# Raw-engine cross-attention kernel: two key branches, split float32r projections, staged prologue and a five-engine software pipeline

A Trainium2 kernel in raw Bass, reviewed for correctness before it was run.

## The reference

~~~python
import numpy as np
import jax
import jax.numpy as jnp
def _softmax(x, axis=-1):
    return jax.nn.softmax(x, axis=axis)
def _gelu(x):
    return jax.nn.gelu(x, approximate=True)
def _silu(x):
    return jax.nn.silu(x)
def _sigmoid(x):
    return jax.nn.sigmoid(x)
def _layernorm(x, axis=-1, eps=1e-05):
    m = jnp.mean(x, axis=axis, keepdims=True)
    v = jnp.var(x, axis=axis, keepdims=True)
    return (x - m) / jnp.sqrt(v + eps)
def _scatter_add(tgt, idx, src, axis=0):
    return tgt.at[idx].add(src)
def _segment_sum(src, seg, n):
    return jax.ops.segment_sum(src, seg, n)
kernel_name = 'mk_xattn_seq_d1_seqx_r2_e184a8'
def setup_inputs(seed: int=0):
    np.random.seed(seed)
    _w = jnp.asarray
    def _rec_inputs():
        import jax
        import jax.numpy as jnp
        _rk = jax.random.key(seed)
        x = -0.0001108 + 0.9999 * jax.random.normal(jax.random.fold_in(_rk, 1), (2, 2048, 640), jnp.float32)
        _lenS = 2048 - jax.random.randint(jax.random.fold_in(_rk, 7), (2,), 0, max(1, 2048 // 4) + 1, jnp.int32)
        _lenS2 = 154 - jax.random.randint(jax.random.fold_in(_rk, 8), (2,), 0, max(1, 154 // 4) + 1, jnp.int32)
        _ctx_2048P = jax.random.normal(jax.random.fold_in(_rk, 11), (2, 16, 1024), jnp.float32)
        _ctx_2048c = jax.random.dirichlet(jax.random.fold_in(_rk, 511), 0.3 * jnp.ones((16,), jnp.float32), (2, 154))
        _ctx_2048t = jnp.einsum('bsk,bkd->bsd', _ctx_2048c, _ctx_2048P)
        _ctx_2048t = _ctx_2048t * jax.lax.rsqrt(jnp.mean(jnp.square(_ctx_2048t)) + 1e-12) * 0.953939
        ctx_2048 = -0.000395056 + 1.00006 * (_ctx_2048t + 0.3 * jax.random.normal(jax.random.fold_in(_rk, 611), (2, 154, 1024), jnp.float32))
        return (x, ctx_2048)
    x, ctx_2048 = _rec_inputs()
    def _L0_xattn_setup():
        import jax, jax.numpy as jnp
        import numpy as np
        NUM_HEADS = 20
        TEXT_LEN = 77
        IP_SCALE = 1.0
        def _attend(q, k, v, sm_scale):
            scores = jnp.einsum('bhsd,bhld->bhsl', q, k) * sm_scale
            probs = jax.nn.softmax(scores, axis=-1)
            return jnp.einsum('bhsl,bhld->bhsd', probs, v)
        def _split_heads(x, h):
            b, s, c = x.shape
            return x.reshape(b, s, h, c // h).transpose(0, 2, 1, 3)
        def _merge_heads(x):
            b, h, s, d = x.shape
            return x.transpose(0, 2, 1, 3).reshape(b, s, h * d)
        key = jax.random.key(seed)
        ks = jax.random.split(key, 8)
        B, S, C, CC, L = (8, 2048, 640, 1024, TEXT_LEN + 4)
        sd_q = 1.0 / np.sqrt(C)
        sd_kv = 1.0 / np.sqrt(CC)
        return {'hidden_states': jax.random.normal(ks[0], (B, S, C), jnp.float32), 'encoder_hidden_states': jax.random.normal(ks[1], (B, L, CC), jnp.float32), 'Wq': jax.random.normal(ks[2], (C, C), jnp.float32) * sd_q, 'Wk': jax.random.normal(ks[3], (C, CC), jnp.float32) * sd_kv, 'Wv': jax.random.normal(ks[4], (C, CC), jnp.float32) * sd_kv, 'Wk_ip': jax.random.normal(ks[5], (C, CC), jnp.float32) * sd_kv, 'Wv_ip': jax.random.normal(ks[6], (C, CC), jnp.float32) * sd_kv, 'Wo': jax.random.normal(ks[7], (C, C), jnp.float32) * sd_q, 'bo': jnp.zeros((C,), jnp.float32)}
    _L0_xattn_all = _L0_xattn_setup()
    _L0_xattn_in = {k: v for k, v in _L0_xattn_all.items() if k in ('Wq', 'Wk', 'Wv', 'Wk_ip', 'Wv_ip', 'Wo', 'bo')}
    del _L0_xattn_all
    return {'x': x, 'ctx_2048': ctx_2048, 'L0_xattn_Wq': _L0_xattn_in['Wq'], 'L0_xattn_Wk': _L0_xattn_in['Wk'], 'L0_xattn_Wv': _L0_xattn_in['Wv'], 'L0_xattn_Wk_ip': _L0_xattn_in['Wk_ip'], 'L0_xattn_Wv_ip': _L0_xattn_in['Wv_ip'], 'L0_xattn_Wo': _L0_xattn_in['Wo'], 'L0_xattn_bo': _L0_xattn_in['bo']}
def reference(x, ctx_2048, L0_xattn_Wq, L0_xattn_Wk, L0_xattn_Wv, L0_xattn_Wk_ip, L0_xattn_Wv_ip, L0_xattn_Wo, L0_xattn_bo):
    import jax
    import jax.numpy as jnp
    def _L0_xattn_ref(hidden_states, encoder_hidden_states, Wq, Wk, Wv, Wk_ip, Wv_ip, Wo, bo):
        import jax, jax.numpy as jnp
        import numpy as np
        NUM_HEADS = 20
        TEXT_LEN = 77
        IP_SCALE = 1.0
        def _attend(q, k, v, sm_scale):
            scores = jnp.einsum('bhsd,bhld->bhsl', q, k) * sm_scale
            probs = jax.nn.softmax(scores, axis=-1)
            return jnp.einsum('bhsl,bhld->bhsd', probs, v)
        def _split_heads(x, h):
            b, s, c = x.shape
            return x.reshape(b, s, h, c // h).transpose(0, 2, 1, 3)
        def _merge_heads(x):
            b, h, s, d = x.shape
            return x.transpose(0, 2, 1, 3).reshape(b, s, h * d)
        residual = hidden_states
        B, S, C = hidden_states.shape
        H = NUM_HEADS
        D = C // H
        sm_scale = 1.0 / jnp.sqrt(jnp.asarray(D, hidden_states.dtype))
        text = encoder_hidden_states[:, :TEXT_LEN, :]
        ip = encoder_hidden_states[:, TEXT_LEN:, :]
        q = _split_heads(hidden_states @ Wq.T, H)
        k = _split_heads(text @ Wk.T, H)
        v = _split_heads(text @ Wv.T, H)
        out_text = _merge_heads(_attend(q, k, v, sm_scale))
        k_ip = _split_heads(ip @ Wk_ip.T, H)
        v_ip = _split_heads(ip @ Wv_ip.T, H)
        out_ip = _merge_heads(_attend(q, k_ip, v_ip, sm_scale))
        out = out_text + IP_SCALE * out_ip
        out = out @ Wo.T + bo
        return out + residual
    x = _L0_xattn_ref(x, ctx_2048, L0_xattn_Wq, L0_xattn_Wk, L0_xattn_Wv, L0_xattn_Wk_ip, L0_xattn_Wv_ip, L0_xattn_Wo, L0_xattn_bo)
    return x
_drawn_inputs = setup_inputs
def setup_inputs(seed=0):
    import zlib
    import numpy as np
    out = dict(_drawn_inputs(seed))
    spreads = {'L0_xattn_bo': (0.0, 0.1)}
    factors = {}
    for name, (base, spread) in spreads.items():
        noise = np.random.default_rng([zlib.crc32(name.encode()), seed]).standard_normal(out[name].shape)
        drawn = base * np.exp(spread * noise) if base else spread * noise
        out[name] = jnp.asarray(drawn.astype(out[name].dtype))
    for name, factor in factors.items():
        out[name] = (out[name] * factor).astype(out[name].dtype)
    return out
~~~

## The kernel

A first version; none has passed the check yet.

The kernel computes both cross-attention branches, the output projection, bias and residual for 16 tiles of 256 tokens, on five hand-synchronised engines. The q and output projections use three float32r passes over high and low parts, and scores fold the high/low products and the max shift into one 98-row contraction. K and V are projected once in a prologue, where ScalarE and VectorE share the PSUM evacuation. The steady loop then overlaps the scores of one unit with the max search of the next and the output projection of the previous tile.

~~~python
from contextlib import ExitStack
import numpy as np
import concourse.bass as bass
from concourse import mybir
ACT = mybir.ActivationFunctionType
ALU = mybir.AluOpType
AXIS = mybir.AxisListType
F32 = mybir.dt.float32
F32R = mybir.dt.float32r
P = 128
BATCHES, SEQ, C, CTX_C = 2, 2048, 640, 1024
HEADS, KEYS, BRANCHES = 20, 77, 2
D = C // HEADS
SCALE = float(np.float32(1.0) / np.sqrt(np.float32(D)))
GROUP = P // D
GROUPS = C // P
CTX_CHUNKS = CTX_C // P
N = 256
SUB = N // P
TILES = BATCHES * SEQ // N
STEPS = TILES // BATCHES
UNITS = TILES * GROUPS
BLK = GROUP * KEYS
SHIFT_ROW = 3 * D
STACK = SHIFT_ROW + BRANCHES
MAXES = SUB * BRANCHES
A_ITEMS = MAXES + 1
X_ITEMS = 2 * GROUPS
V_COLS = C // 2
DMA = 16
class Unit:
    def __init__(self, t, c):
        carry, c = divmod(c, GROUPS * BATCHES)
        self.t, self.c = t + carry, c
        self.batch, self.g = divmod(c, GROUPS)
        self.slot = c % 2
        self.fixed = isinstance(self.t, int)
    def plus(self, k):
        return Unit(self.t, self.c + k)
    def tile_plus(self, k):
        return Unit(self.t, self.c - self.g + k * GROUPS)
    def number(self, scale=1, plus=0):
        return self.t * (GROUPS * BATCHES * scale) + (self.c * scale + plus)
    def tile(self, scale=1, plus=0):
        return self.t * (BATCHES * scale) + (self.batch * scale + plus)
    def uses_of_slot(self, scale=1):
        return self.t * (GROUPS * BATCHES // 2 * scale) + (self.c // 2 + 1) * scale
    def exists(self):
        return not self.fixed or 0 <= self.t < STEPS
def wait(eng, sem, value):
    if not isinstance(value, int) or value > 0:
        eng.wait_ge(sem, value)
def wait_all(eng, *waits):
    waits = [(sem, value if isinstance(value, int) else eng.snap(value)) for sem, value in waits]
    for sem, value in waits:
        wait(eng, sem, value)
def build(nc, x_d, ctx_d, wq_d, wk_d, wv_d, wo_d, bo_d, out_d):
    with ExitStack() as stack:
        def sbuf(name, shape, dt=F32, scope=stack):
            return scope.enter_context(nc.sbuf_tensor(name, shape, dt))
        def psum(name):
            return stack.enter_context(nc.psum_tensor(name, [P, 512], F32))
        def sem(name):
            return stack.enter_context(nc.semaphore(name))
        wq_hi = sbuf("wq_hi", [P, GROUPS, C], F32R)
        wq_lo = sbuf("wq_lo", [P, GROUPS, C], F32R)
        wo_hi = sbuf("wo_hi", [P, GROUPS, C], F32R)
        wo_lo = sbuf("wo_lo", [P, GROUPS, C], F32R)
        k_stack = sbuf("k_stack", [P, BRANCHES, HEADS, BATCHES, KEYS], F32R)
        k_diag = sbuf("k_diag", [P, BRANCHES, GROUPS, BATCHES, GROUP, KEYS], F32R)
        v = sbuf("v", [P, BRANCHES, BATCHES, C])
        bo = sbuf("bo", [P, GROUPS])
        ident = sbuf("ident", [P, P])
        sum_first = sbuf("sum_first", [P, D])
        sum_one = sbuf("sum_one", [P, 2 * D])
        spread = sbuf("spread", [P, BRANCHES * GROUPS, GROUP, D], F32R)
        x_raw = sbuf("x_raw", [P, GROUPS, N])
        x_hi = sbuf("x_hi", [P, BATCHES, GROUPS, N], F32R)
        x_lo = sbuf("x_lo", [P, BATCHES, GROUPS, N], F32R)
        q_hi = sbuf("q_hi", [P, 2, N], F32R)
        q_stack = sbuf("q_stack", [P, 2, GROUP, N], F32R)
        row_max = sbuf("row_max", [P, 2, SUB, BRANCHES * GROUP])
        max_rows = sbuf("max_rows", [BRANCHES * GROUP, 2, N], F32R)
        stage = [sbuf(f"stage{i}", [P, CTX_CHUNKS * C]) for i in range(2)]
        probs = stage[0][:, 0:GROUP * BRANCHES * N].rearrange("p (j n) -> p j n", j=GROUP)
        scaled = stage[0][:, GROUP * BRANCHES * N:][:, 0:2 * BRANCHES * N].rearrange("p (s n) -> p s n", s=2)
        pv_sb = stage[1][:, 0:GROUPS * BRANCHES * N].rearrange("p (g n) -> p g n", g=GROUPS)
        attn = stage[1][:, GROUPS * BRANCHES * N:][:, 0:GROUPS * N].rearrange("p (g n) -> p g n", g=GROUPS)
        res = stage[1][:, GROUPS * (BRANCHES + 1) * N:][:, 0:GROUPS * N].rearrange("p (g n) -> p g n", g=GROUPS)
        with ExitStack() as before:
            ctx = sbuf("ctx", [P, CTX_CHUNKS, BRANCHES, BATCHES, KEYS], scope=before)
        attn_hi = sbuf("attn_hi", [P, GROUPS, N], F32R)
        attn_lo = sbuf("attn_lo", [P, GROUPS, N], F32R)
        inv = sbuf("inv", [P, N])
        inv_hi = sbuf("inv_hi", [P, N], F32R)
        inv_lo = sbuf("inv_lo", [P, N], F32R)
        q_ps = psum("q_ps")
        x_ps = psum("x_ps")
        a_ps = [psum("a_ps0"), psum("a_ps1")]
        b_ps = [psum("b_ps0"), psum("b_ps1")]
        pv_ps = psum("pv_ps")
        sum_ps = psum("sum_ps")
        x_loaded = sem("x_loaded")
        wq_loaded = sem("wq_loaded")
        ctx_loaded = sem("ctx_loaded")
        bo_loaded = sem("bo_loaded")
        wk_loaded = [sem(f"wk_loaded{br}") for br in range(BRANCHES)]
        wv_loaded = [sem(f"wv_loaded{br}") for br in range(BRANCHES)]
        wo_loaded = sem("wo_loaded")
        wq_hi_done, wq_lo_done = sem("wq_hi_done"), sem("wq_lo_done")
        wo_hi_done, wo_lo_done = sem("wo_hi_done"), sem("wo_lo_done")
        zeroed = sem("zeroed")
        consts = sem("consts")
        shift_done = sem("shift_done")
        k_acc = sem("k_acc")
        k_hi_done = sem("k_hi_done")
        k_lo_done = sem("k_lo_done")
        k_copied = sem("k_copied")
        v_acc, v_done = sem("v_acc"), sem("v_done")
        probs_zeroed = sem("probs_zeroed")
        x_hi_done, x_lo_done = sem("x_hi_done"), sem("x_lo_done")
        q_acc = sem("q_acc")
        q_hi_done = sem("q_hi_done")
        q_top_done = sem("q_top_done")
        q_low_done = sem("q_low_done")
        a_ready, a_drained = sem("a_ready"), sem("a_drained")
        max_in = [sem(f"max_in{s}") for s in range(2)]
        b_ready, b_drained = sem("b_ready"), sem("b_drained")
        pv_ready = sem("pv_ready")
        pv_drained = sem("pv_drained")
        inv_done = sem("inv_done")
        x_ready, x_drained = sem("x_ready"), sem("x_drained")
        attn_done = sem("attn_done")
        attn_hi_done, attn_lo_done = sem("attn_hi_done"), sem("attn_lo_done")
        res_loaded = sem("res_loaded")
        stored = sem("stored")
        INV_STEPS = 3
        K_ITEMS = BRANCHES * GROUPS
        V_ITEMS = BRANCHES * BATCHES * (C // V_COLS)
        block = stack.enter_context(nc.Block())
        def stages(emit):
            def pair(t):
                for c in range(GROUPS * BATCHES):
                    emit(Unit(t, c))
            pair(0)
            with emit.engine.Fori(1, STEPS - 1) as t:
                pair(t)
            pair(STEPS - 1)
            for c in range(GROUPS):
                emit(Unit(STEPS, c))
        @block.sync
        def _(sp):
            sp.dma_start(x_raw[:], x_d[0, 0]).then_inc(x_loaded, DMA)
            sp.dma_start(stage[0][:, 0:GROUPS * C], wq_d).then_inc(wq_loaded, DMA)
            sp.dma_start(ctx[:], ctx_d).then_inc(ctx_loaded, DMA)
            sp.dma_start(stage[1][:], wk_d[0]).then_inc(wk_loaded[0], DMA)
            sp.dma_start(bo[:], bo_d).then_inc(bo_loaded, DMA)
            sp.wait_ge(wq_hi_done, 1)
            sp.wait_ge(wq_lo_done, 1)
            sp.dma_start(stage[0][:], wk_d[1]).then_inc(wk_loaded[1], DMA)
            sp.wait_ge(x_hi_done, 1)
            sp.wait_ge(x_lo_done, 1)
            sp.dma_start(x_raw[:], x_d[0, 1]).then_inc(x_loaded, DMA)
            sp.wait_ge(k_acc, GROUPS)
            sp.dma_start(stage[1][:], wv_d[0]).then_inc(wv_loaded[0], DMA)
            sp.wait_ge(k_acc, K_ITEMS)
            sp.dma_start(stage[0][:], wv_d[1]).then_inc(wv_loaded[1], DMA)
            sp.wait_ge(v_acc, V_ITEMS // 2)
            sp.dma_start(stage[1][:, 0:GROUPS * C], wo_d).then_inc(wo_loaded, DMA)
            def maxima(u):
                wait_all(sp, (a_drained, u.number(A_ITEMS, A_ITEMS)),
                         (b_ready, u.number(GROUP, -GROUP)))
                for br in range(BRANCHES):
                    sp.dma_start(q_stack[SHIFT_ROW + br:SHIFT_ROW + br + 1, u.slot].bitcast(F32),
                                 max_rows[br * GROUP:(br + 1) * GROUP, u.slot, :].bitcast(F32)).then_inc(max_in[u.slot], DMA)
            def store(u, m):
                wait(sp, x_drained, u.tile(X_ITEMS, GROUPS + m + 1))
                sp.dma_start(out_d[u.t, u.batch, :, m, :], res[:, m, :]).then_inc(stored, DMA)
            def emit(u):
                before, ahead = u.tile_plus(-1), u.tile_plus(2)
                if u.g == 0 and u.tile_plus(-2).exists():
                    for m in range(GROUPS - 2, GROUPS):
                        store(u.tile_plus(-2), m)
                if u.g == 1:
                    if before.exists():
                        wait(sp, stored, before.tile(GROUPS * DMA))
                        if before.fixed and before.number() == 0:
                            sp.wait_ge(wo_hi_done, 1)
                            sp.wait_ge(wo_lo_done, 1)
                        sp.dma_start(res[:], x_d[before.t, before.batch]).then_inc(res_loaded, DMA)
                    if ahead.exists() and u.exists():
                        wait_all(sp, (x_hi_done, u.tile(1, 2)),
                                 (x_lo_done, u.tile(1, 2)))
                        sp.dma_start(x_raw[:], x_d[ahead.t, ahead.batch]).then_inc(x_loaded, DMA)
                if u.g >= 2 and before.exists():
                    store(before, u.g - 2)
                if u.exists() and u.plus(1).exists():
                    maxima(u.plus(1))
            maxima(Unit(0, 0))
            emit.engine = sp
            stages(emit)
            last = Unit(STEPS - 1, GROUPS)
            for m in range(GROUPS - 2, GROUPS):
                store(last, m)
            sp.wait_ge(stored, TILES * GROUPS * DMA)
        @block.gpsimd
        def _(pool):
            nc.gpsimd.memset(ident[:], 0.0).then_inc(consts, 1)
            pool.wait_ge(consts, 1)
            nc.gpsimd.affine_select(out=ident[:], in_=ident[:], compare_op=ALU.not_equal, fill=1.0, base=0,
                                    pattern=[[-1, P]], channel_multiplier=1).then_inc(consts, 1)
            nc.gpsimd.memset(sum_one[:], 0.0).then_inc(consts, 1)
            nc.gpsimd.memset(sum_first[:], 1.0).then_inc(consts, 1)
            pool.wait_ge(consts, 4)
            nc.gpsimd.memset(sum_one[:, D - 1:D], 1.0).then_inc(consts, 1)
            nc.gpsimd.memset(sum_first[:, 1:BRANCHES * GROUPS], 0.0).then_inc(consts, 1)
            nc.gpsimd.memset(k_diag[:, 1].bitcast(F32), 0.0).then_inc(zeroed, 1)
            nc.gpsimd.memset(spread[:].bitcast(F32), 0.0).then_inc(consts, 1)
            pool.wait_ge(consts, 7)
            nc.gpsimd.affine_select(out=spread[:], in_=spread[:], compare_op=ALU.not_equal, fill=1.0, base=0,
                                    pattern=[[-1, BRANCHES * GROUPS], [-D, GROUP], [0, D]],
                                    channel_multiplier=1).then_inc(consts, 1)
            def split_x(u):
                wait(pool, x_hi_done, u.tile(1, 1))
                nc.gpsimd.tensor_tensor(x_lo[:, u.batch], x_raw[:], x_hi[:, u.batch].bitcast(F32),
                                        ALU.subtract).then_inc(x_lo_done, 1)
            def add_branches(u):
                n = u.tile(X_ITEMS, u.g + 1)
                wait(pool, x_drained, n)
                s = u.slot
                nc.gpsimd.tensor_tensor(attn[:, u.g, :], scaled[:, s, 0:N], scaled[:, s, N:2 * N],
                                        ALU.add).then_inc(attn_done, 1)
            def attn_low(u):
                wait(pool, attn_hi_done, u.number(1, 1))
                nc.gpsimd.tensor_tensor(attn_lo[:, u.g, :], attn[:, u.g, :], attn_hi[:, u.g, :].bitcast(F32),
                                        ALU.subtract).then_inc(attn_lo_done, 1)
            def emit(u):
                before, ahead = u.tile_plus(-1), u.tile_plus(1)
                if u.g == 0 and before.exists():
                    for g in range(GROUPS):
                        add_branches(before.plus(g))
                        if g:
                            attn_low(before.plus(g - 1))
                    attn_low(before.plus(GROUPS - 1))
                if u.g == 1 and ahead.exists():
                    split_x(ahead)
            split_x(Unit(0, 0))
            emit.engine = pool
            stages(emit)
        @block.scalar
        def _(act):
            act.wait_ge(x_loaded, DMA)
            nc.scalar.activation(x_hi[:, 0], x_raw[:], ACT.Copy).then_inc(x_hi_done, 1)
            act.wait_ge(wq_loaded, DMA)
            nc.scalar.activation(wq_hi[:], stage[0][:, 0:GROUPS * C].rearrange("p (k c) -> p k c", k=GROUPS),
                                 ACT.Copy).then_inc(wq_hi_done, 1)
            def q_high(u):
                wait(act, q_acc, u.number(1, 1))
                wait(act, a_ready, u.number(A_ITEMS, -A_ITEMS))
                nc.scalar.activation(q_hi[:, u.slot, :], q_ps[:, 0:N], ACT.Copy).then_inc(q_hi_done, 1)
            def q_top(u, heads):
                wait(act, b_ready, u.number(GROUP, -GROUP))
                for j in heads:
                    done = nc.scalar.activation(q_stack[0:D, u.slot, j, :], q_ps[j * D:(j + 1) * D, 0:N], ACT.Copy)
                    if j == GROUP - 1:
                        done.then_inc(q_top_done, 1)
            def exp(u, j):
                wait(act, b_ready, u.number(GROUP, j + 1))
                if j == 0:
                    wait(act, pv_ready, u.number())
                nc.scalar.activation(probs[0:KEYS, j, :], b_ps[j % 2][0:KEYS, :], ACT.Exp).then_inc(b_drained, 1)
            def keep_pv(u):
                wait(act, pv_ready, u.number(1, 1))
                wait(act, x_drained, u.tile(X_ITEMS, u.g + 1 - X_ITEMS))
                nc.scalar.activation(pv_sb[:, u.g, :], pv_ps[:], ACT.Copy).then_inc(pv_drained, 1)
            def split_x(u):
                wait(act, x_loaded, u.tile(DMA, DMA))
                wait(act, q_acc, u.number(1, -GROUPS))
                nc.scalar.activation(x_hi[:, u.batch], x_raw[:], ACT.Copy).then_inc(x_hi_done, 1)
            def attn_high(u):
                wait(act, attn_done, u.number(1, 1))
                nc.scalar.activation(attn_hi[:, u.g, :], attn[:, u.g, :], ACT.Copy).then_inc(attn_hi_done, 1)
            def emit(u):
                before, ahead, nxt = u.tile_plus(-1), u.tile_plus(1), u.plus(1)
                move_q = u.exists() and nxt.exists()
                if move_q:
                    q_high(nxt)
                if u.exists():
                    exp(u, 0)
                    exp(u, 1)
                if move_q:
                    q_top(nxt, range(0, 2))
                if u.exists():
                    exp(u, 2)
                if move_q:
                    q_top(nxt, range(2, GROUP))
                if u.exists():
                    exp(u, 3)
                ends = u.g == 0 and before.exists()
                if ends:
                    attn_high(before)
                    attn_high(before.plus(1))
                if u.exists():
                    keep_pv(u)
                if ends:
                    for g in range(2, GROUPS):
                        attn_high(before.plus(g))
                if u.g == 1 and ahead.exists():
                    split_x(ahead)
            act.wait_ge(zeroed, 2)
            for item in range(K_ITEMS):
                br, g = divmod(item, GROUPS)
                act.wait_ge(k_acc, item + 1)
                for j in range(GROUP):
                    rows = slice(j * D, (j + 1) * D)
                    done = nc.scalar.activation(
                        k_diag[rows, br, g, :, j, :],
                        a_ps[item % 2][rows, 0:BATCHES * KEYS].rearrange("p (b n) -> p b n", b=BATCHES),
                        ACT.Copy, scale=SCALE)
                done.then_inc(k_hi_done, 1)
                act.wait_ge(k_hi_done, item + 1)
                for j in range(GROUP):
                    nc.scalar.activation(k_stack[0:D, br, g * GROUP + j], k_diag[j * D:(j + 1) * D, br, g, :, j, :],
                                         ACT.Copy).then_inc(k_copied, 1)
                if item == 0:
                    q_high(Unit(0, 0))
                    q_top(Unit(0, 0), range(GROUP))
            for item in range(0, V_ITEMS, 2):
                br, b, half = item // 4, item // 2 % 2, item % 2
                act.wait_ge(v_acc, item + 1)
                nc.scalar.activation(v[0:KEYS, br, b, half * V_COLS:(half + 1) * V_COLS],
                                     b_ps[half][0:KEYS, 0:V_COLS], ACT.Copy).then_inc(v_done, 1)
            act.wait_ge(wo_loaded, DMA)
            nc.scalar.activation(wo_hi[:], stage[1][:, 0:GROUPS * C].rearrange("p (k c) -> p k c", k=GROUPS),
                                 ACT.Copy).then_inc(wo_hi_done, 1)
            act.wait_ge(probs_zeroed, 1)
            act.wait_ge(wo_lo_done, 1)
            emit.engine = act
            stages(emit)
        @block.vector
        def _(dve):
            nc.vector.memset(k_diag[:, 0].bitcast(F32), 0.0).then_inc(zeroed, 1)
            nc.vector.memset(k_stack[SHIFT_ROW:STACK].bitcast(F32), 1.0).then_inc(shift_done, 1)
            nc.vector.memset(v[64:P], 0.0).then_inc(v_done, 1)
            dve.wait_ge(wq_hi_done, 1)
            nc.vector.tensor_tensor(wq_lo[:], stage[0][:, 0:GROUPS * C].rearrange("p (k c) -> p k c", k=GROUPS),
                                    wq_hi[:].bitcast(F32), ALU.subtract).then_inc(wq_lo_done, 1)
            dve.wait_ge(consts, 2)
            dve.wait_ge(shift_done, 1)
            for br in range(BRANCHES):
                pick = ident[SHIFT_ROW:STACK, SHIFT_ROW + br:SHIFT_ROW + br + 1]
                nc.vector.tensor_scalar(k_stack[SHIFT_ROW:STACK, br], k_stack[SHIFT_ROW:STACK, br].bitcast(F32),
                                        pick, -1.0, ALU.mult, ALU.mult).then_inc(shift_done, 1)
            def q_low(u, heads):
                wait(dve, q_hi_done, u.number(1, 1))
                wait(dve, b_ready, u.number(GROUP, -GROUP))
                for j in heads:
                    rows = slice(j * D, (j + 1) * D)
                    nc.vector.tensor_tensor(q_stack[D:2 * D, u.slot, j, :], q_ps[rows, 0:N],
                                            q_hi[rows, u.slot, :].bitcast(F32), ALU.subtract)
                    done = nc.vector.tensor_copy(q_stack[2 * D:3 * D, u.slot, j, :], q_hi[rows, u.slot, :].bitcast(F32))
                    if j == GROUP - 1:
                        done.then_inc(q_low_done, 1)
            def max_piece(u, k):
                item = u.number(A_ITEMS, k)
                sub, br = divmod(k, BRANCHES)
                wait(dve, a_ready, u.number(A_ITEMS, k + 1))
                bank = a_ps[(u.c * A_ITEMS + k) % 2]
                nc.vector.tensor_reduce(row_max[:, u.slot, sub, br * GROUP:(br + 1) * GROUP],
                                        bank[:, 0:BLK].rearrange("p (j n) -> p j n", j=GROUP), AXIS.X,
                                        ALU.max).then_inc(a_drained, 1)
            def max_turned(u):
                wait(dve, a_ready, u.number(A_ITEMS, A_ITEMS))
                wait(dve, max_in[u.slot], u.uses_of_slot(BRANCHES * DMA) - BRANCHES * DMA)
                nc.vector.tensor_copy(max_rows[:, u.slot, :],
                                      a_ps[(u.c * A_ITEMS + MAXES) % 2][0:BRANCHES * GROUP, 0:N]).then_inc(a_drained, 1)
            def invert_sums(u):
                wait(dve, pv_ready, u.number(1, 1))
                wait(dve, x_ready, u.tile(X_ITEMS, GROUPS - X_ITEMS))
                nc.vector.reciprocal(inv[:], sum_ps[:, 0:N]).then_inc(inv_done, 1)
                wait(dve, inv_done, u.tile(INV_STEPS, 1))
                nc.vector.tensor_copy(inv_hi[:], inv[:]).then_inc(inv_done, 1)
                wait(dve, inv_done, u.tile(INV_STEPS, 2))
                nc.vector.tensor_tensor(inv_lo[:], inv[:], inv_hi[:].bitcast(F32), ALU.subtract).then_inc(inv_done, 1)
            def normalise(u):
                wait(dve, x_ready, u.tile(X_ITEMS, u.g + 1))
                wait(dve, pv_drained, u.number(1, 1))
                wait(dve, attn_done, u.number(1, -1))
                nc.vector.tensor_tensor(scaled[:, u.slot, :], x_ps[:], pv_sb[:, u.g, :],
                                        ALU.mult).then_inc(x_drained, 1)
            def finish(u, m):
                wait(dve, x_ready, u.tile(X_ITEMS, GROUPS + m + 1))
                if m == 0:
                    wait(dve, res_loaded, u.tile(DMA, DMA))
                nc.vector.scalar_tensor_tensor(out=res[:, m, :], in0=x_ps[:, 0:N], scalar=bo[:, m:m + 1],
                                               in1=res[:, m, :], op0=ALU.add, op1=ALU.add).then_inc(x_drained, 1)
            def emit(u):
                before, nxt = u.tile_plus(-1), u.plus(1)
                drains = []
                if before.exists():
                    if u.g == 0:
                        drains = [lambda g=g: normalise(before.plus(g)) for g in range(GROUPS)]
                    elif u.g < GROUPS - 1:
                        drains = [lambda: finish(before, u.g - 1)]
                    else:
                        drains = [lambda m=m: finish(before, m) for m in range(GROUPS - 2, GROUPS)]
                find = u.exists() and nxt.exists()
                order = [("max", 0), ("max", 1), ("low", 0), ("max", 2), ("low", 1), ("max", 3), ("turn", 0),
                         ("low", 2), ("low", 3)]
                at = {0: [0, 3, 5, 6, 7], GROUPS - 1: [5, 7]}.get(u.g, [6])
                for n, (what, k) in enumerate(order):
                    for d, place in zip(drains, at):
                        if place == n:
                            d()
                    if find and what == "max":
                        max_piece(nxt, k)
                    if find and what == "turn":
                        max_turned(nxt)
                    if find and what == "low":
                        q_low(nxt, [k])
                if u.exists() and u.g == GROUPS - 1:
                    invert_sums(u)
            for item in range(K_ITEMS):
                br, g = divmod(item, GROUPS)
                dve.wait_ge(k_hi_done, item + 1)
                for j in range(GROUP):
                    rows = slice(j * D, (j + 1) * D)
                    done = nc.vector.scalar_tensor_tensor(
                        out=k_stack[2 * D:3 * D, br, g * GROUP + j],
                        in0=a_ps[item % 2][rows, 0:BATCHES * KEYS].rearrange("p (b n) -> p b n", b=BATCHES),
                        scalar=SCALE, in1=k_diag[rows, br, g, :, j, :].bitcast(F32), op0=ALU.mult, op1=ALU.subtract)
                done.then_inc(k_lo_done, 1)
                for j in range(GROUP):
                    nc.vector.tensor_copy(k_stack[D:2 * D, br, g * GROUP + j],
                                          k_diag[j * D:(j + 1) * D, br, g, :, j, :].bitcast(F32)).then_inc(k_copied, 1)
                if item == 0:
                    q_low(Unit(0, 0), range(GROUP))
            for k in range(MAXES):
                max_piece(Unit(0, 0), k)
            max_turned(Unit(0, 0))
            dve.wait_ge(v_done, 1)
            for item in range(1, V_ITEMS, 2):
                br, b, half = item // 4, item // 2 % 2, item % 2
                dve.wait_ge(v_acc, item + 1)
                nc.vector.tensor_copy(v[0:KEYS, br, b, half * V_COLS:(half + 1) * V_COLS],
                                      b_ps[half][0:KEYS, 0:V_COLS]).then_inc(v_done, 1)
            nc.vector.memset(probs[64:P], 0.0).then_inc(probs_zeroed, 1)
            dve.wait_ge(wo_hi_done, 1)
            nc.vector.tensor_tensor(wo_lo[:], stage[1][:, 0:GROUPS * C].rearrange("p (k c) -> p k c", k=GROUPS),
                                    wo_hi[:].bitcast(F32), ALU.subtract).then_inc(wo_lo_done, 1)
            dve.wait_ge(bo_loaded, DMA)
            emit.engine = dve
            stages(emit)
        @block.tensor
        def _(pe):
            def three_pass(out, hi, lo, moving_hi, moving_lo):
                steps = [(w, m, k) for w, m in ((hi, moving_hi), (lo, moving_hi), (hi, moving_lo)) for k in range(GROUPS)]
                for n, (w, m, k) in enumerate(steps):
                    yield lambda w=w, m=m, k=k, n=n: nc.tensor.matmul(
                        out, w(k), m(k), start=(n == 0), stop=(n == len(steps) - 1), skip_group_check=True)
            def project_q(u):
                if u.g == 0:
                    wait(pe, x_hi_done, u.tile(1, 1))
                    wait(pe, x_lo_done, u.tile(1, 1))
                wait(pe, q_top_done, u.number())
                wait(pe, q_low_done, u.number())
                cols = slice(u.g * P, (u.g + 1) * P)
                for step in three_pass(q_ps[:, 0:N], lambda k: wq_hi[:, k, cols], lambda k: wq_lo[:, k, cols],
                                       lambda k: x_hi[:, u.batch, k, :], lambda k: x_lo[:, u.batch, k, :]):
                    done = step()
                done.then_inc(q_acc, 1)
            def max_scores(u, k):
                sub, br = divmod(k, BRANCHES)
                if k == 0:
                    wait(pe, q_hi_done, u.number(1, 1))
                wait(pe, a_drained, u.number(A_ITEMS, k - 1))
                nc.tensor.matmul(a_ps[(u.c * A_ITEMS + k) % 2][:, 0:BLK], q_hi[:, u.slot, sub * P:(sub + 1) * P],
                                 k_diag[:, br, u.g, u.batch].rearrange("p j n -> p (j n)"),
                                 start=True, stop=True).then_inc(a_ready, 1)
            def turn_maxima(u):
                wait(pe, a_drained, u.number(A_ITEMS, MAXES))
                for sub in range(SUB):
                    done = nc.tensor.transpose(
                        a_ps[(u.c * A_ITEMS + MAXES) % 2][0:BRANCHES * GROUP, sub * P:(sub + 1) * P],
                        row_max[:, u.slot, sub, :], ident[:])
                done.then_inc(a_ready, 1)
            def scores(u, j):
                if j == 0:
                    wait(pe, q_top_done, u.number(1, 1))
                    wait(pe, q_low_done, u.number(1, 1))
                    wait(pe, max_in[u.slot], u.uses_of_slot(BRANCHES * DMA))
                wait(pe, b_drained, u.number(GROUP, j - 1))
                for br in range(BRANCHES):
                    done = nc.tensor.matmul(b_ps[j % 2][0:KEYS, br * N:(br + 1) * N],
                                            k_stack[0:STACK, br, u.g * GROUP + j, u.batch, :],
                                            q_stack[0:STACK, u.slot, j, :], start=True, stop=True)
                done.then_inc(b_ready, 1)
            def sums_and_pv(u):
                wait(pe, b_drained, u.number(GROUP, GROUP))
                if u.g == 0:
                    wait(pe, inv_done, u.tile(INV_STEPS))
                wait(pe, pv_drained, u.number())
                for br in range(BRANCHES):
                    c = BRANCHES * u.g + br
                    first = c == 0
                    for j in range(GROUP):
                        nc.tensor.matmul(sum_ps[j * D:(j + 1) * D, 0:N],
                                         sum_first[:] if first else sum_one[:, D - 1 - c:2 * D - 1 - c],
                                         probs[:, j, br * N:(br + 1) * N], start=first,
                                         stop=(c == BRANCHES * GROUPS - 1), skip_group_check=True)
                for br in range(BRANCHES):
                    for j in range(GROUP):
                        h = u.g * GROUP + j
                        done = nc.tensor.matmul(pv_ps[j * D:(j + 1) * D, br * N:(br + 1) * N],
                                                v[:, br, u.batch, h * D:(h + 1) * D],
                                                probs[:, j, br * N:(br + 1) * N], start=True, stop=True)
                done.then_inc(pv_ready, 1)
            def spread_inverse(u):
                if u.g == 0:
                    wait(pe, inv_done, u.tile(INV_STEPS, INV_STEPS))
                wait(pe, x_drained, u.tile(X_ITEMS, u.g))
                for br in range(BRANCHES):
                    sel = spread[:, BRANCHES * u.g + br].rearrange("p j d -> p (j d)")
                    nc.tensor.matmul(x_ps[:, br * N:(br + 1) * N], sel, inv_hi[:], start=True, stop=False,
                                     skip_group_check=True)
                    done = nc.tensor.matmul(x_ps[:, br * N:(br + 1) * N], sel, inv_lo[:], start=False, stop=True,
                                            skip_group_check=True)
                done.then_inc(x_ready, 1)
            def project_out(u, m):
                cols = slice(m * P, (m + 1) * P)
                steps = list(three_pass(x_ps[:, 0:N], lambda k: wo_hi[:, k, cols], lambda k: wo_lo[:, k, cols],
                                        lambda k: attn_hi[:, k, :], lambda k: attn_lo[:, k, :]))
                def first():
                    if m == 0:
                        wait(pe, attn_hi_done, u.number(1, GROUPS))
                        wait(pe, attn_lo_done, u.number(1, GROUPS))
                    wait(pe, x_drained, u.tile(X_ITEMS, GROUPS + m))
                    steps[0]()
                return [first, *steps[1:-1], lambda: steps[-1]().then_inc(x_ready, 1)]
            def emit(u):
                before, nxt = u.tile_plus(-1), u.plus(1)
                find = u.exists() and nxt.exists()
                deal = [[] for _ in range(5)]
                if before.exists():
                    if u.g == 0:
                        deal = [[lambda g=g: spread_inverse(before.plus(g))] for g in range(GROUPS)]
                    elif u.g < GROUPS - 1:
                        s = project_out(before, u.g - 1)
                        deal = [s[0:5], s[5:10], s[10:13], s[13:15], []]
                    else:
                        s = project_out(before, GROUPS - 2)
                        r = project_out(before, GROUPS - 1)
                        deal = [s[0:7], s[7:15], r[0:5], r[5:10], r[10:15]]
                def tile_end(n):
                    for step in deal[n]:
                        step()
                if u.exists():
                    scores(u, 0)
                    scores(u, 1)
                tile_end(0)
                if find:
                    max_scores(nxt, 0)
                    max_scores(nxt, 1)
                if u.exists():
                    scores(u, 2)
                tile_end(1)
                if find:
                    max_scores(nxt, 2)
                if u.exists():
                    scores(u, 3)
                tile_end(2)
                if find:
                    max_scores(nxt, 3)
                tile_end(3)
                if find:
                    turn_maxima(nxt)
                tile_end(4)
                if u.exists():
                    sums_and_pv(u)
                if u.exists() and u.plus(2).exists():
                    project_q(u.plus(2))
            def project_k(item):
                br, g = divmod(item, GROUPS)
                if item % GROUPS == 0:
                    pe.wait_ge(wk_loaded[br], DMA)
                if item >= 2:
                    pe.wait_ge(k_lo_done, item - 1)
                wk = stage[(br + 1) % 2][:].rearrange("p (k c) -> p k c", k=CTX_CHUNKS)
                for k in range(CTX_CHUNKS):
                    done = nc.tensor.matmul(a_ps[item % 2][:, 0:BATCHES * KEYS], wk[:, k, g * P:(g + 1) * P],
                                            ctx[:, k, br].rearrange("p b n -> p (b n)"),
                                            start=(k == 0), stop=(k == CTX_CHUNKS - 1))
                done.then_inc(k_acc, 1)
            def project_v(item):
                br, b, half = item // 4, item // 2 % 2, item % 2
                if item % 4 == 0:
                    pe.wait_ge(wv_loaded[br], DMA)
                if item >= 2:
                    pe.wait_ge(v_done, item)
                wv = stage[(br + 1) % 2][:].rearrange("p (k c) -> p k c", k=CTX_CHUNKS)
                for k in range(CTX_CHUNKS):
                    done = nc.tensor.matmul(b_ps[half][0:KEYS, 0:V_COLS], ctx[:, k, br, b, :],
                                            wv[:, k, half * V_COLS:(half + 1) * V_COLS],
                                            start=(k == 0), stop=(k == CTX_CHUNKS - 1))
                done.then_inc(v_acc, 1)
            pe.wait_ge(wq_hi_done, 1)
            pe.wait_ge(wq_lo_done, 1)
            project_q(Unit(0, 0))
            pe.wait_ge(ctx_loaded, DMA)
            for item in range(K_ITEMS):
                project_k(item)
            pe.wait_ge(k_hi_done, K_ITEMS)
            pe.wait_ge(k_lo_done, K_ITEMS)
            project_q(Unit(0, 1))
            for k in range(MAXES):
                max_scores(Unit(0, 0), k)
            pe.wait_ge(consts, 8)
            turn_maxima(Unit(0, 0))
            for item in range(V_ITEMS):
                project_v(item)
            pe.wait_ge(v_done, V_ITEMS + 1)
            pe.wait_ge(k_copied, K_ITEMS * BRANCHES * GROUP)
            pe.wait_ge(shift_done, 1 + BRANCHES)
            emit.engine = pe
            stages(emit)
def kernel(x, ctx_2048, L0_xattn_Wq, L0_xattn_Wk, L0_xattn_Wv, L0_xattn_Wk_ip, L0_xattn_Wv_ip, L0_xattn_Wo, L0_xattn_bo):
    import concourse.bacc as bacc
    from concourse.bass_utils import run_bass_kernel_spmd
    def chunked(w):
        w = np.asarray(w)
        return np.ascontiguousarray(w.T.reshape(w.shape[1] // P, P, w.shape[0]).transpose(1, 0, 2)).reshape(P, -1)
    x = np.asarray(x)
    ctx = np.asarray(ctx_2048)
    arrays = {
        "x_in": np.ascontiguousarray(x.reshape(BATCHES, STEPS, N, GROUPS, P).transpose(1, 0, 4, 3, 2)),
        "ctx_in": np.ascontiguousarray(ctx.reshape(BATCHES, BRANCHES, KEYS, CTX_CHUNKS, P).transpose(4, 3, 1, 0, 2)),
        "wq_in": chunked(L0_xattn_Wq),
        "wk_in": np.stack([chunked(L0_xattn_Wk), chunked(L0_xattn_Wk_ip)]),
        "wv_in": np.stack([chunked(L0_xattn_Wv), chunked(L0_xattn_Wv_ip)]),
        "wo_in": chunked(L0_xattn_Wo),
        "bo_in": np.ascontiguousarray(np.asarray(L0_xattn_bo).reshape(GROUPS, P).T),
    }
    nc = bacc.Bacc("TRN2", target_bir_lowering=False, num_devices=1)
    args = [nc.dram_tensor(name, a.shape, mybir.dt.from_np(a.dtype), kind="ExternalInput").ap()
            for name, a in arrays.items()]
    out = nc.dram_tensor("y_out", (STEPS, BATCHES, P, GROUPS, N), F32, kind="ExternalOutput").ap()
    build(nc, *args, out)
    y = run_bass_kernel_spmd(nc, [arrays], core_ids=[0]).results[0]["y_out"]
    return np.ascontiguousarray(y.transpose(1, 0, 4, 3, 2)).reshape(BATCHES, SEQ, C)
~~~

## The check

The check is the build for the chip, then a run in the instruction-level simulator with its race detector on. The run must end, and the outputs must be finite and agree with the reference within bounds. The ways it can end:

A. it passes
B. a data race: two accesses to the same memory (SBUF, PSUM or DRAM) that nothing orders, a PSUM bank conflict among them
C. a semaphore race: a wait that different increments can meet, or an increment or clear that is not ordered with a wait and can change what the wait sees
D. deadlock or hang: instructions wait on each other for ever, whether the build finds the cycle, the simulator stops, or the run times out
E. NaN or inf turns up in an output or on the way
F. wrong values: finite, but they differ from the reference by more than the check allows
G. a read of memory that was never written or still holds another tile's data, or an access out of bounds
H. the build refuses the kernel: no space, an operand or instruction that the hardware rules do not allow, or a check of the builder such as low-precision accumulation
I. the chip stops the program with an error

## The review, before the run

**Space.** The SBUF tensors add up to about 209,056 bytes per partition. `ctx` is released before `attn_hi` and `attn_lo` take its bytes. The Trainium skill's SBUF page gives about 208 KiB (212,992) usable, so it fits. PSUM uses exactly eight banks. The last `ctx` read precedes the first `attn_hi` write through `v_acc`, `x_drained` and `attn_done`.

**Score banks.** `max_scores` waits for `a_drained` at 5n+k-1, which covers the previous user of that bank. `scores` does the same with `b_drained` at 4n+j-1. Both semaphores have one incrementing engine. Safe.

**q buffers.** `project_q` waits for `q_top_done` and `q_low_done`. `q_high` waits for `a_ready` at 5n-5. Writers of `q_stack` wait for `b_ready` at 4n-4. The waits at 5n-5 and 4n-4 cover the unit two back. ScalarE (`q_top`) and VectorE (`q_low`) may read bank `q_ps` at the same time with no order between them. That matters only if reads against reads count as a bank conflict.

**Max rows.** Each unit has two DMAs adding 32 to `max_in[slot]`. All waits are at whole multiples of 32, and the slot is reissued only after its earlier reader. Safe. The destination is `[1, 4, 256]` and the source `[4, 256]`: the element order matches, but a strict shape check would refuse it.

**Tile end.** `x_ps`, `pv_sb`, `scaled`, `inv_*` and `res` each have a drain wait of the right count (10 per tile for x, 3 for inv). At `u.g == 1`, `stored` equals exactly the stores issued so far. The g=0 chain of PE, VectorE, Pool and ScalarE closes without a cycle: `normalise(4)` needs `add_branches(2)`, which needs `attn_high(0)`, which needs only `exp(u, 3)` and `add_branches(0)`. Drain units at t=8 and negative `tile_plus` map correctly.

**Uninitialised data.** `v[64:P]` and `probs[64:P]` are zeroed before rows 0..76 are written. `sum_first` leaves ones in columns 10..31, so the reciprocal of unused rows is finite. `k_diag` is zeroed and `zeroed` is awaited at its total of 2.

**Numerics.** Scores are k_hi·q_hi + k_hi·q_lo + k_lo·q_hi minus an approximate max shared by all keys of the branch. The layouts of `chunked`, `ctx_in` and `y_out` agree with the reference.

**Shared counters.** `k_copied` is incremented by ScalarE and VectorE, but PE waits only for its full total of 80. `zeroed` is also awaited in full. `v_done` differs: VectorE adds 1 for the memset, ScalarE adds 1 per even item and VectorE 1 per odd item. PE waits on partial values:

`if item >= 2: pe.wait_ge(v_done, item)`

At item 2 the threshold is 2. It is meant to be memset plus item 0, so that `b_ps[0]` is free. ScalarE drains item 0 after `v_acc >= 1`, and VectorE drains item 1 after `v_acc >= 2`. Nothing orders ScalarE's item 0 against VectorE's item 1. Memset plus item 1 also gives 2, and PE could then overwrite `b_ps[0]` while ScalarE still reads it.

Item 3 has the mirror case: memset, item 0 and item 2 give 3 while VectorE still owes item 1 in `b_ps[1]`. Normal timing hides this, because eight fp32 matmuls take far longer than one copy, so values would come out right. The order is nevertheless not enforced. The final wait for `V_ITEMS + 1` is unambiguous.

VectorE's own `wait_ge(v_done, 1)` is sound: the memset precedes the `a_drained` increments that PE needs before `project_v(0)`.

**Least trusted place.** The partial waits on `v_done` in `project_v`. One counter per half, or per draining engine, would remove the ambiguity.

Chances: A 13%, B 10%, C 60%, D 2%, E 1%, F 2%, G 1%, H 10%, I 1%.

Forecast: C

## The result

The version failed with a data race.

~~~text
PsumBankConflict: PSUM bank conflict (core 0): DVE READ(q_ps) and the earlier Activation READ(q_ps) both use PSUM bank 0, partitions 0-31, and nothing orders them: the earlier instruction is Activation instruction #12 and engine DVE is only synchronized with Activation instructions through #11. Two engines may not access one 2048-byte PSUM bank within the same 32-partition quadrant at the same time, reads included and whether or not their bytes overlap (here partitions 0-31 on Activation and 0-31 on DVE): the bank is one single-ported RAM per partition and the hardware does not arbitrate. On trn2 the NEFF runs to completion and NRT reports TRAINIUM_NC_ERROR_TYPE_PSUM_COLLISION (NRT_EXEC_COMPLETED_WITH_ERR, code 1004), a colliding read can return corrupted data and a colliding Activation or DVE write is mostly dropped; measured for every pairing of a PE write, an Activation read or write and a DVE read or write in one block, clean across quadrants and across banks. Order the two with a semaphore wait, or put them on different banks. (neuron-cc's scheduler fences such pairs, in a pass concourse does not run; Tile serializes the accesses to each PSUM bank.)
Prior Instruction I-652 : ACT Activation out=[dt.float32r@q_stack_set:[[2048, 32], [1, 256]]] in=[dt.float32@q_ps_set:[[512, 32], [1, 256]], 0, 1, 0] func=ActivationFunctionType.Copy 
Current Instruction I-1654 : DVE TensorTensor wait:S[q_hi_done]>=1 out=[dt.float32r@q_stack_set+65536:[[2048, 32], [1, 256]]] in=[dt.float32@q_ps_set:[[512, 32], [1, 256]], dt.float32@q_hi_set:[[512, 32], [1, 256]]] op=AluOpType.subtract 
~~~

## The repair

A later version passed the same check. Against the failing version:

~~~diff
--- before.py
+++ after.py
@@ -50,10 +50,6 @@
 def wait(eng, sem, value):
     if not isinstance(value, int) or value > 0:
         eng.wait_ge(sem, value)
-def wait_all(eng, *waits):
-    waits = [(sem, value if isinstance(value, int) else eng.snap(value)) for sem, value in waits]
-    for sem, value in waits:
-        wait(eng, sem, value)
 def build(nc, x_d, ctx_d, wq_d, wk_d, wv_d, wo_d, bo_d, out_d):
     with ExitStack() as stack:
         def sbuf(name, shape, dt=F32, scope=stack):
@@ -116,7 +112,9 @@
         k_hi_done = sem("k_hi_done")
         k_lo_done = sem("k_lo_done")
         k_copied = sem("k_copied")
-        v_acc, v_done = sem("v_acc"), sem("v_done")
+        v_acc = sem("v_acc")
+        v_done = [sem(f"v_done{half}") for half in range(2)]
+        v_zeroed = sem("v_zeroed")
         probs_zeroed = sem("probs_zeroed")
         x_hi_done, x_lo_done = sem("x_hi_done"), sem("x_lo_done")
         q_acc = sem("q_acc")
@@ -168,8 +166,7 @@
             sp.wait_ge(v_acc, V_ITEMS // 2)
             sp.dma_start(stage[1][:, 0:GROUPS * C], wo_d).then_inc(wo_loaded, DMA)
             def maxima(u):
-                wait_all(sp, (a_drained, u.number(A_ITEMS, A_ITEMS)),
-                         (b_ready, u.number(GROUP, -GROUP)))
+                wait(sp, a_drained, u.number(A_ITEMS, A_ITEMS))
                 for br in range(BRANCHES):
                     sp.dma_start(q_stack[SHIFT_ROW + br:SHIFT_ROW + br + 1, u.slot].bitcast(F32),
                                  max_rows[br * GROUP:(br + 1) * GROUP, u.slot, :].bitcast(F32)).then_inc(max_in[u.slot], DMA)
@@ -189,8 +186,7 @@
                             sp.wait_ge(wo_lo_done, 1)
                         sp.dma_start(res[:], x_d[before.t, before.batch]).then_inc(res_loaded, DMA)
                     if ahead.exists() and u.exists():
-                        wait_all(sp, (x_hi_done, u.tile(1, 2)),
-                                 (x_lo_done, u.tile(1, 2)))
+                        wait(sp, x_lo_done, u.tile(1, 2))
                         sp.dma_start(x_raw[:], x_d[ahead.t, ahead.batch]).then_inc(x_loaded, DMA)
                 if u.g >= 2 and before.exists():
                     store(before, u.g - 2)
@@ -260,8 +256,10 @@
                 nc.scalar.activation(q_hi[:, u.slot, :], q_ps[:, 0:N], ACT.Copy).then_inc(q_hi_done, 1)
             def q_top(u, heads):
                 wait(act, b_ready, u.number(GROUP, -GROUP))
+                wait(act, q_hi_done, u.number(1, 1))
                 for j in heads:
-                    done = nc.scalar.activation(q_stack[0:D, u.slot, j, :], q_ps[j * D:(j + 1) * D, 0:N], ACT.Copy)
+                    done = nc.scalar.activation(q_stack[0:D, u.slot, j, :],
+                                                q_hi[j * D:(j + 1) * D, u.slot, :].bitcast(F32), ACT.Copy)
                     if j == GROUP - 1:
                         done.then_inc(q_top_done, 1)
             def exp(u, j):
@@ -320,16 +318,17 @@
                 done.then_inc(k_hi_done, 1)
                 act.wait_ge(k_hi_done, item + 1)
                 for j in range(GROUP):
-                    nc.scalar.activation(k_stack[0:D, br, g * GROUP + j], k_diag[j * D:(j + 1) * D, br, g, :, j, :],
+                    nc.scalar.activation(k_stack[0:D, br, g * GROUP + j], k_diag[j * D:(j + 1) * D, br, g, :, j, :].bitcast(F32),
                                          ACT.Copy).then_inc(k_copied, 1)
                 if item == 0:
                     q_high(Unit(0, 0))
                     q_top(Unit(0, 0), range(GROUP))
+            act.wait_ge(v_zeroed, 1)
             for item in range(0, V_ITEMS, 2):
                 br, b, half = item // 4, item // 2 % 2, item % 2
                 act.wait_ge(v_acc, item + 1)
                 nc.scalar.activation(v[0:KEYS, br, b, half * V_COLS:(half + 1) * V_COLS],
-                                     b_ps[half][0:KEYS, 0:V_COLS], ACT.Copy).then_inc(v_done, 1)
+                                     b_ps[half][0:KEYS, 0:V_COLS], ACT.Copy).then_inc(v_done[half], 1)
             act.wait_ge(wo_loaded, DMA)
             nc.scalar.activation(wo_hi[:], stage[1][:, 0:GROUPS * C].rearrange("p (k c) -> p k c", k=GROUPS),
                                  ACT.Copy).then_inc(wo_hi_done, 1)
@@ -341,7 +340,7 @@
         def _(dve):
             nc.vector.memset(k_diag[:, 0].bitcast(F32), 0.0).then_inc(zeroed, 1)
             nc.vector.memset(k_stack[SHIFT_ROW:STACK].bitcast(F32), 1.0).then_inc(shift_done, 1)
-            nc.vector.memset(v[64:P], 0.0).then_inc(v_done, 1)
+            nc.vector.memset(v[64:P], 0.0).then_inc(v_zeroed, 1)
             dve.wait_ge(wq_hi_done, 1)
             nc.vector.tensor_tensor(wq_lo[:], stage[0][:, 0:GROUPS * C].rearrange("p (k c) -> p k c", k=GROUPS),
                                     wq_hi[:].bitcast(F32), ALU.subtract).then_inc(wq_lo_done, 1)
@@ -438,12 +437,12 @@
             for k in range(MAXES):
                 max_piece(Unit(0, 0), k)
             max_turned(Unit(0, 0))
-            dve.wait_ge(v_done, 1)
+            dve.wait_ge(v_zeroed, 1)
             for item in range(1, V_ITEMS, 2):
                 br, b, half = item // 4, item // 2 % 2, item % 2
                 dve.wait_ge(v_acc, item + 1)
                 nc.vector.tensor_copy(v[0:KEYS, br, b, half * V_COLS:(half + 1) * V_COLS],
-                                      b_ps[half][0:KEYS, 0:V_COLS]).then_inc(v_done, 1)
+                                      b_ps[half][0:KEYS, 0:V_COLS]).then_inc(v_done[half], 1)
             nc.vector.memset(probs[64:P], 0.0).then_inc(probs_zeroed, 1)
             dve.wait_ge(wo_hi_done, 1)
             nc.vector.tensor_tensor(wo_lo[:], stage[1][:, 0:GROUPS * C].rearrange("p (k c) -> p k c", k=GROUPS),
@@ -462,7 +461,6 @@
                 if u.g == 0:
                     wait(pe, x_hi_done, u.tile(1, 1))
                     wait(pe, x_lo_done, u.tile(1, 1))
-                wait(pe, q_top_done, u.number())
                 wait(pe, q_low_done, u.number())
                 cols = slice(u.g * P, (u.g + 1) * P)
                 for step in three_pass(q_ps[:, 0:N], lambda k: wq_hi[:, k, cols], lambda k: wq_lo[:, k, cols],
@@ -596,7 +594,7 @@
                 if item % 4 == 0:
                     pe.wait_ge(wv_loaded[br], DMA)
                 if item >= 2:
-                    pe.wait_ge(v_done, item)
+                    pe.wait_ge(v_done[half], item // 2)
                 wv = stage[(br + 1) % 2][:].rearrange("p (k c) -> p k c", k=CTX_CHUNKS)
                 for k in range(CTX_CHUNKS):
                     done = nc.tensor.matmul(b_ps[half][0:KEYS, 0:V_COLS], ctx[:, k, br, b, :],
@@ -618,7 +616,8 @@
             turn_maxima(Unit(0, 0))
             for item in range(V_ITEMS):
                 project_v(item)
-            pe.wait_ge(v_done, V_ITEMS + 1)
+            for half in range(2):
+                pe.wait_ge(v_done[half], V_ITEMS // 2)
             pe.wait_ge(k_copied, K_ITEMS * BRANCHES * GROUP)
             pe.wait_ge(shift_done, 1 + BRANCHES)
             emit.engine = pe
~~~

## Which parts matter

Each of these was run through the same check:

- only the part of the repair at lines 171 to 193 (from `wait_all(sp, (a_drained, u.number(A_ITEMS, A_ITEMS)),`) of the failing version: failed with a data race, as before
- the repair without its part at lines 263 to 328 (from `for j in heads:`) of the failing version: failed with a data race, as before

## Why

**The conflict.** Two engines evacuate `q_ps`. On ScalarE, `q_high` copies `q_ps[:, 0:N]` into `q_hi` and raises `q_hi_done`. Then `q_top` goes back to PSUM for each head:

`done = nc.scalar.activation(q_stack[0:D, u.slot, j, :], q_ps[j * D:(j + 1) * D, 0:N], ACT.Copy)`

On VectorE, `q_low` waits with `wait(dve, q_hi_done, u.number(1, 1))` and then reads `q_ps[rows, 0:N]` for its subtraction. `q_hi_done` marks the end of `q_high`, not of `q_top`. The increment attached to `q_top` is `q_top_done`, which PE waits on and VectorE never does. The `b_ready` wait in both functions concerns an earlier unit. So for each head of `Unit(0, 0)`, nothing orders the two reads of the same 32 partitions.

**The count.** In ScalarE's prologue the activations are `x_hi` (1), `wq_hi` (2), four `k_diag` copies (3 to 6), four `k_stack` copies (7 to 10), `q_high` (11) and `q_top` with j = 0 (12). The tool says the earlier instruction is "Activation instruction #12" and that DVE "is only synchronized with Activation instructions through #11". The wait shown, `S[q_hi_done]>=1`, is the value for `Unit(0, 0)`. The VectorE output offset 65536 is 32 partitions times 2048 elements, which is row D of `q_stack`, slot 0, head 0. The reported pair is therefore `q_top` and `q_low` of `Unit(0, 0)`, head 0. The code repeats the pattern for later units, but the run stopped at the first.

**What cures it.** In the repair `q_top` reads `q_hi[j * D:(j + 1) * D, u.slot, :].bitcast(F32)` from SBUF. ScalarE's only remaining read of `q_ps` is `q_high`, and `q_hi_done` puts that before VectorE's reads. The conflicting access is gone, so this is a cure and does not merely silence the check. `q_hi` already holds the float32r copy of the same columns, so the rows should carry the same values.

The added `wait(act, q_hi_done, u.number(1, 1))` guards the read-after-write on ScalarE that the new source creates. Dropping `wait(pe, q_top_done, u.number())` from `project_q` follows from the change: `q_low_done` implies `q_hi_done`, and no other reader of `q_ps` is left.

**What the runs of parts decide.** The repair without lines 263 to 328 still failed with a data race, so that part is needed. By its line range it holds the `q_top` change, the `q_hi_done` wait, the `k_stack` bitcast and the `v_zeroed` wait on ScalarE. No run separates these, and the tool message points only at the `q_top` read. That run also lacked PE's `q_top_done` wait, and its message is not printed, so its racing pair may differ from the original one.

The SP changes alone (the `wait_all` calls replaced, the `b_ready` and `x_hi_done` waits dropped) failed as before, so they are no cure. The split of `v_done` into two counters stayed in place in the other failing run, and it touches neither `q_top` nor `q_low`, so it does not cure this conflict either.

**Not settled.** Whether the shared `v_done` would have been reported once this conflict was gone is not run. Ordering VectorE behind `q_top` by a wait, while keeping both PSUM reads, is also not run.

## On a chip

It would probably do harm: the Trainium skill's PSUM page measured overlapping ScalarE and VectorE reads of one bank and quadrant as raising `PSUM_COLLISION` on every execute (status 1004), with the readers mostly getting wrong data. In the prologue `q_top` follows `q_high` directly on ScalarE, and the wait of `q_low` is met when `q_high` completes, so overlap is likely there, but no chip run of this kernel is shown.

## The review in hindsight

The review found the faulty pair and set it aside: "ScalarE (`q_top`) and VectorE (`q_low`) may read bank `q_ps` at the same time with no order between them. That matters only if reads against reads count as a bank conflict." That condition was left open, although the PSUM page of the Trainium skill settles it: reads against reads are included, ScalarE with VectorE among them. With that rule the sentence is already forecast B, yet B got 10%.

Three lines of code would have completed the check. `q_low` waits on `q_hi_done`, `q_high` is what raises it, and `q_top` reads `q_ps` afterwards in the same 32-row slices.

The probability went to `v_done` instead. The ambiguity described there follows from the code, and the later version splits that counter. But the first error the check reported was the bank conflict, whose pair occurs in the prologue right after the first K item, well before the `v_done` waits. The review did not ask which of the two would come first.

## What to carry to other kernels

List the readers and writers of each PSUM bank per 32-partition quadrant, and require an order between any two engines on it, two reads included. A semaphore raised by one instruction says nothing about a later read by the same engine. When an engine has already copied a bank to SBUF, letting its later steps wait for that copy and read it removes the second PSUM access, as the passing version here does.
